# A change to a kernel

A Trainium2 kernel in raw Bass for eight cores. Each change is traced through the code before it is run; then its result is given, and at the end why.

## The inputs

From the reference program:

~~~python
kernel_name = 'mk_decoder_postln_d2_seqx_r8_bf7d46'
~~~

The reference program's inputs, by name, type and shape, before any split over the cores:

~~~text
x: float32 [32, 128, 128]
ctx_1024: float32 [32, 128, 128]
fside_BxSx4_0: float32 [32, 128, 4]
L0_attn_Wq: float32 [128, 128]
L0_attn_bq: float32 [128]
L0_attn_Wk: float32 [32, 128]
L0_attn_bk: float32 [32]
L0_attn_Wv: float32 [32, 128]
L0_attn_bv: float32 [32]
L0_attn_Wo: float32 [128, 128]
L0_attn_bo: float32 [128]
L0_xattn_Wq: float32 [128, 1024]
L0_xattn_Wk: float32 [128, 1024]
L0_xattn_Wv: float32 [128, 1024]
L0_xattn_Wo: float32 [1024, 128]
L0_ffn_switch_w: float32 [128, 8]
L0_ffn_switch_b: float32 [8]
L0_ffn_w1: float32 [8, 128, 512]
L0_ffn_b1: float32 [8, 512]
L0_ffn_w2: float32 [8, 512, 128]
L0_ffn_b2: float32 [8, 128]
L1_attn_w_qkv: float32 [3072, 128]
L1_attn_w_out: float32 [128, 1024]
L1_attn_b_out: float32 [128]
L1_xattn_Wq: float32 [1024, 128]
L1_xattn_bq: float32 [1024]
L1_xattn_Wk: float32 [1024, 128]
L1_xattn_bk: float32 [1024]
L1_xattn_Wv: float32 [1024, 128]
L1_xattn_bv: float32 [1024]
L1_xattn_Wo: float32 [128, 1024]
L1_xattn_bo: float32 [128]
L1_xattn_Wg: float32 [16, 8]
L1_xattn_bg: float32 [16]
L1_ffn_router_w: float32 [128, 8]
L1_ffn_router_b: float32 [8]
L1_ffn_w1: float32 [8, 128, 512]
L1_ffn_b1: float32 [8, 512]
L1_ffn_w2: float32 [8, 512, 128]
L1_ffn_b2: float32 [8, 128]
~~~

## The kernel

This version passes the check below. Parts that the changes do not touch are left out, as marked.

~~~python
from contextlib import ExitStack
import numpy as np
import concourse.bass as bass
from concourse import mybir
F32 = mybir.dt.float32
BF16 = mybir.dt.bfloat16
F32R = mybir.dt.float32r
ALU = mybir.AluOpType
ACT = mybir.ActivationFunctionType
AX = mybir.AxisListType
NCORES = 8
NB = 32 // NCORES
S = 128
D = 128
H = 16
G = 4
HG = H // G
E = 8
F = 512
FC = F // 128
HB = 2
HALVES = NB // HB
TB = HB * S
EPS = 1e-5
CLIP = 1e-6
NEG = -1e30
TWO_PI_HI = 6.28125
# ... lines 28 to 36 stand in the diff
    (("rope", 1), ("geometry", 1)),
    (("rope", 2), ("geometry", 2), ("split0", 0)),
    (("rope", 3), ("cross0", -1), ("geometry", 3), ("split0", 1)),
    (("rope", 4), ("cross0", 0), ("geometry", 4), ("split0", 2)),
    (("rope", 5), ("cross0", 1), ("geometry", 5), ("split0", 3)),
    (("rope", 6), ("cross0", 2), ("geometry", 6)),
    (("cross0", 3), ("experts0", -1), ("geometry", 7)),
    (("cross0", 4), ("geometry", 8), ("experts0", 0)),
    (("cross0", 5), ("experts0", 1), ("values0", 0)),
    (("experts0", 2), ("levels", -1), ("cross1", -3)),
    (("experts0", 3), ("levels", 0)),
    (("levels", 1), ("cross1", -2), ("split1", 0), ("split1", 1)),
    (("levels", 2), ("split1", 2)),
    (("levels", 3), ("values1", 0), ("cross1", -1)),
    (("cross1", 0), ("levels", 4), ("split1", 3)),
    (("cross1", 1),),
    (("cross1", 2),),
    (("cross1", 3), ("experts1", -1)),
    (("cross1", 4), ("experts1", 0)),
    (("cross1", 5), ("experts1", 1)),
    (("experts1", 2),),
    (("experts1", 3),),
)
class Core:
    def __init__(self, nc, stack, dram):
        self.nc, self.stack, self.dram = nc, stack, dram
        self.sems = {}
        self.freed = {}
        self.started = self.sem("constants_set")
        self.stored = self.sem("outputs_stored")
        self.bank = [stack.enter_context(nc.psum_tensor(f"bank{i}", [128, 512], F32)) for i in range(8)]
        self.x_all = self.sb("x_all", [128, NB * D])
        self.xT_all = self.sb("xT_all", [128, NB * S])
        self.cT_all = self.sb("cT_all", [128, NB * S])
        self.logits_all = self.sb("logits_all", [128, NB * E])
        self.ident = self.sb("ident", [128, 128])
        self.half_power = self.sb("half_power", [128, HB])
        self.eps_tile = self.sb("eps_tile", [128, HB])
        self.zeros = self.sb("zeros", [128, 1])
        self.quarter_turn = self.sb("quarter_turn", [128, 1])
        self.half = self.sb("half", [128, 1])
        self.dve_mark = self.sb("dve_mark", [128, 1])
        self.att_wo = self.sb("att_wo", [128, H * 64 // 128, D])
        self.att_w = [self.sb(f"att_w{n}", [128, H * 64]) for n in "qk"]
        with ExitStack() as first:
            self.att_w.append(self.sb("att_wv", [128, H * 64], stack=first))
            self.lev_mem = self.sb("lev_mem", [128, 4 * H * 64], stack=first)
        self.wv_high = self.sb("wv_high", [128, H * 64], F32R)
        self.sb("lev_wqk_place", [128, 2 * H * 64])
        self.wv_low = self.sb("wv_low", [128, H * 64], F32R)
        self.sb("lev_wo_place", [128, H * 64])
        self.lev_w = [self.lev_mem[:, i * H * 64:(i + 1) * H * 64] for i in range(3)]
        self.lev_wo = self.lev_mem[:, 3 * H * 64:4 * H * 64].rearrange("p (c n) -> p c n", n=D)
        self.qT_mem = self.sb("qT_mem", [128, 2, 8 * 192])
        self.kT_mem = self.sb("kT_mem", [128, 2, 8 * 224])
        self.val_mem = self.sb("val_mem", [128, 2, H * 68])
        self.shifted_mem = self.sb("shifted_mem", [128, 2, HG * S])
        self.probs_mem = self.sb("probs_mem", [128, G, HG * S])
        self.ctx_mem = self.sb("ctx_mem", [128, 2, H, 64])
        self.ctxT_mem = self.sb("ctxT_mem", [128, 8, S])
        self.s_x = self.sem("x_loaded")
        self.s_ctx = self.sem("context_loaded")
        self.att_loaded = self.sem("att_weights_loaded")
        self.lev_loaded = self.sem("lev_weights_loaded")
        self.s_wv = self.sem("wv_loaded")
        self.s_wvh = self.sem("wv_high_ready")
        self.s_wvl = self.sem("wv_low_ready")
    def sb(self, name, shape, dt=F32, stack=None):
        return (stack or self.stack).enter_context(self.nc.sbuf_tensor(name, shape, dt))
    def sem(self, name):
        if name not in self.sems:
            self.sems[name] = self.nc.alloc_semaphore(name)
        return self.sems[name]
    def wait_apart(self, v, sem, value):
        v.wait_ge(sem, value)
        v.tensor_copy(self.dve_mark[:, :], self.eps_tile[:, 0:1])
    def take_banks(self, rank, **of):
        self.freed[rank] = {int(name[4:]): told for name, told in of.items()}
        return self.freed, rank
def value_weights(core, layer, old_read=()):
# ... lines 117 to 139 left out
    for bank in banks:
# ... lines 141 to 145 left out
class Geometry:
# ... lines 147 to 151 left out
    def __init__(self, core, emb, scratch):
        NJ, PB, W = self.NJ, self.PB, self.W
        self.core, self.dram, self.emb = core, core.dram, emb
# ... lines 155 to 161 left out
        self.boxes = part(BOXES)
# ... lines 163 to 179 left out
    def load(self, sp):
        sp.dma_start(self.boxes, self.dram["boxes_wide"]).then_inc(self.s_in, 16)
# ... lines 182 to 195 left out
    def gpsimd(self, pool):
        K, pos = self.K, self.pos
        def prepare():
# ... lines 199 to 203 left out
            pool.tensor_scalar(self.size, self.size, 1.0, 1.0, ALU.mult, ALU.add)
            pool.tensor_scalar(self.size_j, self.size_j, 1.0, 1.0, ALU.mult, ALU.add).then_inc(self.s_pre, 1)
            pool.tensor_tensor(lo[0:K], lo[0:K], hi[0:K], ALU.add)
            pool.tensor_tensor(lo_j[0:K], lo_j[0:K], hi_j[0:K], ALU.add).then_inc(self.s_pre, 1)
            pool.wait_ge(self.s_pre, 3)
            pool.tensor_scalar(lo[0:K], lo[0:K], 0.5, 0.0, ALU.mult, ALU.add)
            pool.tensor_scalar(lo_j[0:K], lo_j[0:K], 0.5, 0.0, ALU.mult, ALU.add).then_inc(self.s_pre, 1)
# ... lines 211 to 218 left out
        def angle(q, part):
            t, m, off, n = self.pair(pos, q), self.pair(self.turns, q), self.pair(self.off, q), 7 * q
            if part == 0:
                pool.wait_ge(self.s_log, 2)
                pool.wait_ge(self.s_diff, q + 1)
                pool.tensor_scalar(t, t, 100.0, 0.0, ALU.mult, ALU.add).then_inc(self.s_ang, 1)
                pool.wait_ge(self.s_ang, n + 1)
                pool.tensor_scalar(m, t, float(1 / (2 * np.pi)), MAGIC, ALU.mult, ALU.add).then_inc(self.s_ang, 1)
                pool.wait_ge(self.s_ang, n + 2)
                pool.tensor_scalar(m, m, 1.0, -MAGIC, ALU.mult, ALU.add).then_inc(self.s_ang, 1)
            else:
                for step, turn in enumerate((TWO_PI_HI, TWO_PI_LO)):
                    pool.wait_ge(self.s_ang, n + 3 + 2 * step)
                    pool.tensor_scalar(off, m, -turn, 0.0, ALU.mult, ALU.add).then_inc(self.s_ang, 1)
                    pool.wait_ge(self.s_ang, n + 4 + 2 * step)
                    pool.tensor_tensor(t, t, off, ALU.add).then_inc(self.s_ang, 1)
        def quarter(k, g):
            if (k, g) == (-1, 0):
                prepare()
            for q in range(self.PB):
                if (k, g) == DISTANCE_AT[q]:
                    distance(q)
                for part in range(2):
                    if (k, g) == ANGLE_AT[q][part]:
                        angle(q, part)
        return quarter
    def vector(self, v):
# ... lines 246 to 264 left out
        def quarter(k, g):
# ... lines 266 to 268 left out
            for q in range(self.PB):
                if (k, g) == FLOOR_AT[q]:
                    floor(q)
                elif (k, g) == DIFFERENCE_AT[q]:
                    difference(q)
                elif (k, g) == BOUND_AT[q]:
                    bound(q)
        return quarter
    def scalar(self, act):
# ... lines 278 to 285 left out
        def quarter(k, g):
            if (k, g) == LOG_AT:
                logs()
            elif (k, g) == SINE_AT:
                act.wait_ge(self.s_abs, 2 * self.PB)
                act.activation(self.sines, self.pos, ACT.Sin).then_inc(self.s_feat, 1)
            elif (k, g) == COSINE_AT:
                act.activation(self.cosines, self.cosines, ACT.Sin, bias=self.quarter_turn[:, :], scale=-1.0)\
# ... lines 294 to 296 left out
class Tail:
    def __init__(self, core, st, name, bank, bias=None, router=None, x_ready=None, b0=0, done=0):
        self.core, self.bank, self.bias, self.router, self.x_ready = core, bank, bias, router, x_ready
        self.b0, self.done = b0, done
        self.steps = 3 + (bias is not None)
        sb = lambda n, shape: core.sb(f"{name}{b0}_{n}", shape, stack=st)
        self.res = sb("res", [128, D])
# ... lines 304 to 322 left out
    def residual(self, v, b):
# ... lines 324 to 328 left out
        v.tensor_tensor(self.res[:, :], self.bank[:, 0:D], self.tokens(self.core.x_all, b), ALU.add)\
            .then_inc(self.res_step, 1)
        v.wait_ge(self.res_step, n + 1)
        if self.bias is not None:
            v.tensor_tensor(self.res[:, :], self.res[:, :], self.bias, ALU.add).then_inc(self.res_step, 1)
# ... lines 334 to 337 left out
    def rsqrt(self, pool, b):
        pool.wait_ge(self.res_step, self.before(b + 1))
        pool.tensor_tensor(self.vpe[:, :], self.mv[:, 1:2], self.core.eps_tile[:, 0:1], ALU.add)\
# ... lines 341 to 358 left out
    def move_logits(self, v, b):
        v.wait_ge(self.logits_ready, b + 1)
        lb = b % NB
        v.tensor_tensor(self.core.logits_all[:, lb * E:(lb + 1) * E], self.bank[:, S:S + E], self.router[1],
                        ALU.add).then_inc(self.logits_moved, 1)
# ... lines 364 to 369 left out
def rope_phase(core, st, scratch):
# ... lines 371 to 375 left out
    bank_b, bank_t = core.bank[6], core.bank[7]
# ... lines 377 to 388 left out
    out_w = sb("out_w", [128, 2 * D])
    wo, bias = out_w[:, 0:D], out_w[:, D:2 * D]
# ... lines 391 to 418 left out
    tail = Tail(core, st, "rope", bank_t, bias[:, :], None, lambda b: (core.s_x, 16 * X_LOADS))
    core.take_banks(0, bank0=(s_shift, G * NB), bank1=(s_shift, G * NB), bank2=(s_pT, G * NB), bank3=(s_raw, NB),
                    bank4=(s_mov[0], 2 * NB), bank5=(s_mov[1], NB), bank6=(s_cTm, NB), bank7=(tail.x_moved, NB))
# ... lines 422 to 429 left out
    def tensor(pe):
# ... lines 431 to 483 left out
        def project_out(b):
# ... lines 485 to 487 left out
            pe.matmul(bank_t[:, 0:D], ctxT[:, :], wo[:, :], start=True, stop=True).then_inc(tail.out_ready, 1)
        def turn_x(b):
            pe.wait_ge(tail.res_step, tail.before(b) + 1)
            tail.turn_x(pe, b, bank_t[:, 0:S])
# ... lines 492 to 495 left out
        def quarter(k, g):
# ... lines 497 to 520 left out
            elif g < 2 and 0 <= k - 1 < NB:
# ... lines 522 to 527 left out
    def vector(v):
        def rotate(b):
            v.wait_ge(s_prj[0], 2 * b + 1)
            v.tensor_tensor(z[:, :], bank_j[0][:, 0:192], bqkv[:, :], ALU.add).then_inc(s_mov[0], 1)
# ... lines 532 to 543 left out
            v.tensor_tensor(qpad[:, :, 0:8].rearrange("p (i g) d -> p g i d", g=G),
                            by_group(zc3[:, 0:16, :]), by_group(zs3[:, 0:16, :]), ALU.add)
            v.tensor_tensor(kpad[:, :, 0:8], zc3[:, 16:20, :], zs3[:, 16:20, :], ALU.add).then_inc(s_pad, 1)
# ... lines 547 to 597 left out
    def scalar(act):
# ... lines 599 to 630 left out
        def quarter(k, g):
# ... lines 632 to 638 left out
            if g == 0 and k >= 3:
                tail.move_xT(act, k - 3, bank_t[:, 0:S])
# ... lines 641 to 646 left out
            elif g < 2 and 0 <= k - 1 < NB:
# ... lines 648 to 661 left out
def cross_phase(core, st, layer, x_before, xT_before, router, emb=None, scratch=None,
                fold_after=None, rest_free=None):
    dram = core.dram
    boxes = layer == 1
    w = "x1" if boxes else "x0"
    B0, BEND = NB * layer, NB * (layer + 1)
    HD, CH, FILLS = 64, 8, 3
    SCALE = float(HD) ** -0.5
    sb = lambda n, shape, dt=F32: core.sb(f"cross{layer}_{n}", shape, dt, stack=st)
    sem = lambda n: core.sem(f"cross_{n}")
    bank_s, bank_p, bank_t = core.bank[0:2], core.bank[2], core.bank[6]
    bank_o = core.bank[7 if boxes else 3]
# ... lines 674 to 701 left out
    bias = None
    if boxes:
        KB = 96
        bias = sb("out_bias", [128, D])
# ... lines 706 to 722 left out
        s_bias = sem("bias_step")
        wl += [(bq[:, :], dram["x1_bq"]), (bk[:, :], dram["x1_bk"]), (bv[:, :], dram["x1_bv"]),
               (bias[:, :], broadcast_rows(dram["x1_bo"], 128)),
               (wbox[:, :, :].rearrange("p h j -> p (h j)"), dram["x1_wbox_sel"]),
               (bg_rest[:, :], broadcast_rows(dram["x1_bg"], KB))]
    tail = Tail(core, st, "cross", bank_t, bias[:, :] if boxes else None, (rw[:, :], rb[:, :]), x_before, B0,
                3 * B0)
    before = core.take_banks(
        1 + 3 * layer, bank0=(s_exp, G * BEND), bank1=(s_exp, G * BEND), bank2=(s_pT, G * BEND),
        bank4=(s_mov[1 if boxes else 0], FILLS * BEND), bank6=(tail.logits_moved, BEND),
        **(dict(bank7=(s_cTm, 2 * BEND), bank5=(s_gated, G * NB), bank3=(s_gated, G * NB)) if boxes
           else dict(bank3=(s_cTm, 2 * BEND), bank5=(s_mov[1], FILLS * BEND))))
    def bank_j(b, k):
        return core.bank[5 if k == 1 and (not boxes or b == B0) else 4]
# ... lines 737 to 741 left out
    def load_weights(sp):
# ... lines 743 to 746 left out
        for t, n in zip(core.att_w, "qk" if boxes else "qkv"):
# ... lines 748 to 763 left out
    def tensor(pe):
        def fill(k, b, n):
            if boxes and b > B0 and k == 1:
                pe.wait_ge(s_mov[0], FILLS * b + n + 1)
            elif boxes and b > B0 and (b, n) != (B0 + 1, 0):
                pe.wait_ge(s_mov[1], FILLS * b + n)
            elif b > 0 or n > 0:
                pe.wait_ge(s_mov[k], FILLS * b + n)
        def project(b, part, banks):
# ... lines 773 to 777 left out
            for k in banks:
# ... lines 779 to 786 left out
                elif boxes:
# ... lines 788 to 847 left out
        def project_out(b):
# ... lines 849 to 851 left out
            for c in range(CH):
                mm = pe.matmul(bank_t[:, 0:D], ctxT[:, c, :], wo[:, c, :], start=(c == 0), stop=(c == CH - 1))
            mm.then_inc(tail.out_ready, 1)
        def turn_x(b):
            pe.wait_ge(tail.res_step, tail.before(b) + 1)
            tail.turn_x(pe, b, bank_t[:, 0:S])
        def fold_value_bias():
            pe.wait_ge(s_bias, 1)
            pe.wait_ge(core.att_loaded, 112)
            pe.wait_ge(*fold_after)
            for c in range(CH):
                mm = pe.matmul(bank_t[:, 3 * D:4 * D], bv_wide[:, c, :], wo[:, c, :], start=(c == 0),
                               stop=(c == CH - 1))
            mm.then_inc(s_bias, 1)
        def quarter(k, g):
            b = B0 + k
            now, last, older = 0 <= k < NB, 0 <= k - 1 < NB, k >= 2
# ... lines 869 to 874 left out
            if k == -1:
                if g == 0:
                    pe.wait_ge(s_w, 16 * len(wl))
                    pe.wait_ge(core.s_ctx, 16)
                    pe.wait_ge(core.att_loaded, 112 if boxes else 64)
                    if boxes:
# ... lines 881 to 884 left out
            if k == 0:
                claim(pe, before, *((0, 1), (5, 3) if boxes else (), (2,), ())[g])
            if k == 1:
                claim(pe, before, *((7 if boxes else 3,), (), (), (6,))[g])
            if now and g % 2 == 0:
                scores(b, g)
            if now and boxes and g % 2 == 1:
                box_weights(b, g - 1)
            if k + 1 < NB and boxes and g > 0:
                project(b + 1, g - 1, (1,))
            if last and g % 2 == 0:
# ... lines 896 to 898 left out
            if g >= 2 and now:
                turn_probs(b, g - 2)
            elif g < 2 and last:
                turn_probs(b - 1, g + 2)
            if k + 1 < NB:
                project(b + 1, g, (0,) if boxes else (0, 1))
            if g == 1 and older:
                turn_x(b - 2)
            if g == 3 and last:
                project_out(b - 1)
        return quarter
    def vector(v):
        def empty(b, part):
# ... lines 912 to 920 left out
            if boxes:
                bb = (bq, bk)[part][:, 4:8].rearrange("p (c a) -> p c a", a=1).broadcast_to([128, 4, S])
                v.scalar_tensor_tensor(out=dst, in0=bank_j(b, 1)[:, :].rearrange("p (c n) -> p c n", c=4),
                                       scalar=(SCALE, 1.0)[part], in1=bb, op0=ALU.mult, op1=ALU.add)\
                    .then_inc(s_mov[1], 1)
            else:
                v.tensor_scalar(dst.rearrange("p c n -> p (c n)"), bank_j(b, 1)[:, :], (SCALE, 1.0)[part], None,
                                ALU.mult).then_inc(s_mov[1], 1)
        def gate(b, g):
            lb = b - B0
            v.wait_ge(s_exp, G * b + g + 1)
            if g % 2 == 0:
                v.wait_ge(s_box, 2 * lb + g // 2 + 1)
            for X in range(2):
                p = probs[:, g, :, 64 * X:64 * X + 64]
                box = bank_g[X][:, :].rearrange("p (h n) -> p h n", h=8)[:, g % 2:8:2, :]
                ins = v.scalar_tensor_tensor(out=p, in0=box, scalar=CLIP, in1=p, op0=ALU.max, op1=ALU.mult)
            ins.then_inc(s_gated, 1)
            v.wait_ge(s_gated, G * lb + g + 1)
            v.tensor_reduce(sums[:, g, :], probs[:, g, :, :], AX.X, ALU.add).then_inc(s_sum, 1)
        def largest(b, g):
            t = G * b + g
            v.wait_ge(s_scores, t + 1)
            if t >= 2:
                v.wait_ge(s_exp, t - 1)
            v.tensor_reduce(top[:, g % 2, :], bank_s[g % 2][:, :].rearrange("p (h n) -> p h n", h=HG), AX.X, ALU.max,
                            negate=True).then_inc(s_top, 1)
        def normalise_probs(b, g):
            t = G * b + g
            if boxes:
                gate(b, g)
                v.wait_ge(s_sum, G * (b - B0) + g + 1)
            else:
                v.wait_ge(s_exp, t + 1)
            v.reciprocal(inv[:, g, :], sums[:, g, :]).then_inc(s_inv, 1)
            v.wait_ge(s_inv, t + 1)
            v.tensor_tensor(probs[:, g, :, :], probs[:, g, :, :], inv[:, g, :].rearrange("p (h a) -> p h a", a=1)
                            .broadcast_to([128, HG, S]), ALU.mult).then_inc(s_norm, 1)
        def move_context(b, half):
            v.wait_ge(s_ctx, 2 * b + half + 1)
            if half == 0 and b > B0:
                v.wait_ge(tail.out_ready, b)
            v.tensor_copy(ctxT[:, 4 * half:4 * half + 4, :].rearrange("p c n -> p (c n)"), bank_o[:, :])\
                .then_inc(s_cTm, 1)
        def split_box_bias():
            v.wait_ge(s_w, 16 * len(wl))
            v.tensor_scalar(bq[:, :], bq[:, :], SCALE, None, ALU.mult).then_inc(s_bq, 1)
            v.memset(ones[:, :], 1.0).then_inc(s_bg, 1)
            v.memset(bg_wide[:, :, :], 0.0).then_inc(s_bg, 1)
            n = 2
            for part in range(3):
                v.tensor_copy(bg_part[:, part, :], bg_rest[:, :]).then_inc(s_bg, 1)
                n += 1
                v.wait_ge(s_bg, n)
                if part < 2:
                    v.tensor_tensor(bg_rest[:, :], bg_rest[:, :], bg_part[:, part, :], ALU.subtract)\
                        .then_inc(s_bg, 1)
                    n += 1
                    v.wait_ge(s_bg, n)
            for part in range(3):
                r = 32 * part
                v.tensor_copy(bg_wide[r:r + 1, :, :], bg_part[r:r + 1, part, :].rearrange("p (h n) -> p h n", n=1)
                              .broadcast_to([1, H, 64])).then_inc(s_bg, 1)
        def quarter(k, g):
            b = B0 + k
            now, last, older = 0 <= k < NB, 0 <= k - 1 < NB, k >= 2
            if k == -3:
                if g == 1:
                    split_box_bias()
                return
            if k == -2:
                if g == 1:
                    v.tensor_copy(bv_wide[:, :, :], bv[:, :].rearrange("p (c a) -> p c a", a=1)
                                  .broadcast_to([128, CH, 128])).then_inc(s_bias, 1)
                elif g == 3:
                    v.wait_ge(s_bias, 2)
                    v.tensor_tensor(bias[:, :], bias[:, :], bank_t[:, 3 * D:4 * D], ALU.add).then_inc(s_bias, 1)
                return
            if k == -1:
                if g == 0:
                    v.wait_ge(s_w, 16 * len(wl))
                    if boxes:
                        v.wait_ge(s_bq, 1)
# ... lines 1004 to 1009 stand in the diff
            if g == 0 and older:
                tail.residual(v, b - 2)
            if k + 1 < NB and boxes and g > 0:
                empty(b + 1, g - 1)
            if g == 1 and older:
# ... lines 1015 to 1024 stand in the diff
                empty(b + 1, g)
        return quarter
    def scalar(act):
        def empty(b, part, k=0):
            if part == 3:
                return
            par = b % 2
            act.wait_ge(s_prj[k], FILLS * b + part + 1)
            if part == 2:
                act.activation(val[:, par, 8 * k:8 * k + 8, 0:HD],
                               bank_j(b, k)[:, :].rearrange("p (h d) -> p h d", d=HD), ACT.Copy)\
                    .then_inc(s_mov[k], 1)
                return
            dst = (qT, kT)[part]
            if not boxes:
                act.activation(dst[:, par, 0:4, :].rearrange("p c n -> p (c n)"), bank_j(b, k)[:, :], ACT.Copy,
                               scale=(SCALE, 1.0)[part]).then_inc(s_mov[k], 1)
                return
            for c in range(4):
                ins = act.activation(dst[:, par, 4 * k + c, :], bank_j(b, k)[:, c * S:(c + 1) * S], ACT.Identity,
                                     bias=(bq, bk)[part][:, 4 * k + c:4 * k + c + 1], scale=(SCALE, 1.0)[part])
            ins.then_inc(s_mov[k], 1)
        def move_probs(b, g):
            act.wait_ge(s_turn, G * b + g + 1)
            if b > 0:
                act.wait_ge(s_ctx, 2 * (b - 1) + g // 2 + 1)
            h0 = head(g, 0)
            act.activation(probsT[:, h0:h0 + 7:2, :], bank_p[:, :].rearrange("p (h n) -> p h n", h=HG), ACT.Copy)\
                .then_inc(s_pT, 1)
        def exponentials(b, g):
            t = G * b + g
            act.wait_ge(s_top, t + 1)
            if t >= G:
                act.wait_ge(s_turn, t - 3)
            for i in range(HG):
                at, minus_top = bank_s[g % 2][:, i * S:(i + 1) * S], top[:, g % 2, i:i + 1]
                if boxes:
                    ins = act.activation(probs[:, g, i, :], at, ACT.Exp, bias=minus_top)
                else:
                    ins = act.activation(probs[:, g, i, :], at, ACT.Exp, bias=minus_top,
                                         accum_out=sums[:, g, i:i + 1])
            ins.then_inc(s_exp, 1)
        def move_context(b, half):
            act.wait_ge(s_ctx, 2 * b + half + 1)
            if half == 0 and b > B0:
                act.wait_ge(tail.out_ready, b)
            act.activation(ctxT[:, 4 * half:4 * half + 4, :].rearrange("p c n -> p (c n)"), bank_o[:, :],
                           ACT.Copy).then_inc(s_cTm, 1)
        def quarter(k, g):
            b = B0 + k
            now, last, older = 0 <= k < NB, 0 <= k - 1 < NB, k >= 2
            if k <= -2:
                if (k, g) == (-3, 2):
                    act.wait_ge(*rest_free)
                    act.activation(c_parts[0][:, :], core.cT_all[:, :], ACT.Copy).then_inc(s_ch, 1)
                return
            if k == -1:
                if g == 0:
                    act.wait_ge(s_w, 16 * len(wl))
                    if boxes:
                        act.wait_ge(s_bq, 1)
                empty(B0, g)
                if boxes:
                    empty(B0, g, 1)
                return
            if now and boxes:
                exponentials(b, g)
            if g >= 2 and now:
                move_probs(b, g - 2)
            elif g < 2 and last:
                move_probs(b - 1, g + 2)
            if now and not boxes:
                exponentials(b, g)
            if k + 1 < NB:
                empty(b + 1, g)
            if last and boxes and g % 2 == 0:
                move_context(b - 1, g // 2)
            if g == 1 and older:
                tail.move_xT(act, b - 2, bank_t[:, 0:S])
        return quarter
# ... lines 1105 to 1118 left out
class Experts:
    GATE_STEPS, GATE_EXP = (9, 18), (2, 8)
    def __init__(self, core):
        self.core = core
# ... lines 1123 to 1126 left out
        self.w2 = sb("experts_w2", [128, E, FC, D])
        self.b1 = sb("experts_b1", [128, 2, E, FC])
        self.b2 = sb("experts_b2", [128, E * D])
# ... lines 1130 to 1133 left out
        self.acc = sb("experts_acc", [128, 2, HB, D])
# ... lines 1135 to 1160 left out
        self.s_bias = sem("bias_added")
# ... lines 1162 to 1209 left out
    def layer(self, layer, tail, tail_batches):
        core = self.core
# ... lines 1212 to 1214 left out
        STEPS = E * HALVES
        before = core.take_banks(2 + 3 * layer, bank0=(self.s_a, FC * STEPS * (layer + 1)),
                                 bank1=(self.s_a, FC * STEPS * (layer + 1)),
                                 **{f"bank{n}": (self.s_acc, STEPS * (layer + 1)) for n in at_y})
# ... lines 1219 to 1230 left out
        def tensor(pe):
# ... lines 1232 to 1246 left out
            def values(i):
# ... lines 1248 to 1251 left out
                for t in range(HB):
                    for c in range(FC):
                        mm = pe.matmul(y_half(i)[:, t * D:(t + 1) * D], self.hid[:, i % 2, c, t * S:(t + 1) * S],
                                       self.w2[:, e, c, :], start=(c == 0), stop=(c == FC - 1))
                mm.then_inc(self.s_y, 1)
            def quarter(k, g):
                tile, e, i = step_of(k, g)
                first, last = i % STEPS == 0, i % STEPS == STEPS - 1
# ... lines 1260 to 1268 left out
                if last:
                    values(i)
            return quarter
        def scalar(act):
# ... lines 1273 to 1281 left out
            def quarter(k, g):
# ... lines 1283 to 1293 left out
                elif e == E - 1 and i % STEPS < STEPS - 1:
                    high(tile + 1)
                for c in range(FC):
                    act.wait_ge(self.s_h, 2 * i + c // 2 + 1)
                    act.activation(self.hid[:, i % 2, c, :], hidden_chunk(c), func,
                                   bias=self.b1[:, layer, e, c:c + 1]).then_inc(self.s_a, 1)
# ... lines 1300 to 1302 left out
        def vector(v):
# ... lines 1304 to 1307 left out
            def choose(tile, part):
# ... lines 1309 to 1331 left out
                if part == 0:
# ... lines 1333 to 1337 left out
                    if top2:
                        did(v.scalar_tensor_tensor(out=t_b[:, :, :], in0=gates, scalar=NEG, in1=lg, op0=ALU.mult,
                                                   op1=ALU.add))
                        did(v.tensor_reduce(m_c[:, :], t_b[:, :, :], AX.X, ALU.max))
                        step(v.tensor_tensor(m_d[:, :], m_c[:, :], m_a[:, :], ALU.subtract))
                elif not top2:
                    v.wait_ge(self.s_gexp, tile + 1)
                    did(v.tensor_reduce(m_c[:, :], t_b[:, :, :], AX.X, ALU.add))
                    did(v.reciprocal(m_c[:, :], m_c[:, :]))
                    did(v.tensor_tensor(gates, gates, wide(m_c), ALU.mult))
                else:
                    first_of_largest(t_b[:, :, :], m_c, t_c[:, :, :])
                    v.wait_ge(self.s_gexp, tile + 1)
                    did(v.tensor_scalar(m_a[:, :], m_e[:, :], 1.0, None, ALU.add))
# ... lines 1352 to 1355 left out
                    did(v.tensor_tensor(gates, gates, t_c[:, :, :], ALU.add))
            def add_bias(tile, e):
# ... lines 1358 to 1361 left out
                for t in range(HB):
                    at = self.acc[:, tile % 2, t, :]
                    from_ = tokens(core.x_all, tile)[:, t * D:(t + 1) * D] if e == 0 else at
                    ins = v.scalar_tensor_tensor(out=at, in0=self.b2[:, e * D:(e + 1) * D],
                                                 scalar=self.gates[:, tile % 2, t, e:e + 1], in1=from_,
                                                 op0=ALU.mult, op1=ALU.add)
                ins.then_inc(self.s_bias, 1)
            def add_expert(i):
# ... lines 1370 to 1372 left out
                v.wait_ge(self.s_bias, i + 1)
                for t in range(HB):
                    at = self.acc[:, tile % 2, t, :]
                    ins = v.scalar_tensor_tensor(out=at, in0=y_half(i)[:, t * D:(t + 1) * D],
                                                 scalar=self.gates[:, tile % 2, t, e:e + 1], in1=at,
                                                 op0=ALU.mult, op1=ALU.add)
                ins.then_inc(self.s_acc, 1)
            def normalise(tile):
# ... lines 1381 to 1389 left out
                for t in range(HB):
                    ins = v.tensor_scalar(tokens(core.x_all, tile)[:, t * D:(t + 1) * D],
# ... lines 1392 to 1394 left out
            def quarter(k, g):
                tile, e, i = step_of(k, g)
                first, last = i % STEPS == 0, i % STEPS == STEPS - 1
# ... lines 1398 to 1405 left out
                if e == E - 1 and not last:
# ... lines 1407 to 1412 left out
                if last:
                    add_expert(i)
                    normalise(tile)
                elif e == E - 1:
                    choose(tile + 1, 0)
            return quarter
        def gpsimd(pool):
            def inverse_deviation(tile):
                pool.wait_ge(self.s_norm, 2 * tile + 2)
                pool.tensor_tensor(self.vpe[:, :], self.mv[:, :, 1], core.eps_tile[:, :], ALU.add)\
# ... lines 1423 to 1436 left out
def levels_phase(core, st, x_before):
# ... lines 1438 to 1446 left out
    bank_o, bank_t = core.bank[0:2], core.bank[7]
# ... lines 1448 to 1455 left out
    bias = sb("bias", [128, D])
# ... lines 1457 to 1490 left out
    wl = [(bias[:, :], broadcast_rows(dram["a1_bo"], 128)),
# ... lines 1492 to 1494 left out
    tail = Tail(core, st, "levels", bank_t, bias[:, :], None, x_before)
    SETS = 7
    COARSE_STEPS = 5
    before = core.take_banks(3, bank0=(s_norm, G * NB), bank1=(s_norm, G * NB), bank2=(s_shift, 2 * NB),
                             bank3=(s_shift, 2 * NB), bank4=(s_mov[0], FILLS * NB), bank5=(s_mov[1], FILLS * NB),
                             bank6=(tail.x_moved, NB), bank7=(tail.res_step, tail.before(NB)))
# ... lines 1501 to 1511 left out
        bank = bank_j[f % 2]
# ... lines 1513 to 1516 left out
    def tensor(pe):
        def turn_in(b):
# ... lines 1519 to 1521 left out
            pe.transpose(bank_x[:, (b % 2) * S:(b % 2 + 1) * S], core.x_all[:, b * D:(b + 1) * D],
# ... lines 1523 to 1526 left out
                pe.wait_ge(core.sem("cross_bias_step"), 3)
# ... lines 1528 to 1588 left out
        def turn_context(b, half):
# ... lines 1590 to 1594 left out
            for c in range(4 * half, 4 * half + 4):
                mm = pe.transpose(bank_t[:, (c % 4) * S:(c % 4 + 1) * S],
# ... lines 1597 to 1599 left out
        def project_out(b):
            pe.wait_ge(s_cTm, 2 * (b + 1))
            for c in range(CH):
                mm = pe.matmul(bank_t[:, 0:D], ctxT[:, c, :], wo[:, c, :], start=(c == 0), stop=(c == CH - 1))
            mm.then_inc(tail.out_ready, 1)
        def quarter(k, g):
            more = k + 1 < NB
            if k == -1:
# ... lines 1608 to 1613 left out
                elif g == 2:
                    project(0, 0, 1, 2, 3)
                elif g == 3:
                    project(0, 4, 5)
                return
            if k == NB:
# ... lines 1620 to 1622 left out
                elif g == 1:
                    project_out(k - 1)
                elif g == 2:
# ... lines 1626 to 1645 left out
            elif g == 1:
# ... lines 1647 to 1649 left out
                elif more:
# ... lines 1651 to 1659 left out
            elif g == 2:
# ... lines 1661 to 1689 left out
    def scalar(act):
# ... lines 1691 to 1710 left out
        def move_context(b, half):
            act.wait_ge(s_cT, 2 * b + half + 1)
            act.activation(ctxT[:, 4 * half:4 * half + 4, :].rearrange("p c n -> p (c n)"), bank_t[:, :], ACT.Copy)\
                .then_inc(s_cTm, 1)
        def quarter(k, g):
            if k == -1:
# ... lines 1717 to 1719 left out
                elif g == 2:
                    high(0)
                    empty(0, 0, 1, 2, 3)
                elif g == 3:
                    empty(0, 4, 5)
                return
            if k == NB:
# ... lines 1727 to 1729 left out
                elif g == 2:
# ... lines 1731 to 1745 left out
            elif g == 1:
# ... lines 1747 to 1749 left out
                elif k < NB - 1:
# ... lines 1751 to 1755 left out
            elif g == 2:
# ... lines 1757 to 1766 left out
    def vector(v):
# ... lines 1768 to 1771 left out
        def shift(b, X):
# ... lines 1773 to 1776 left out
            for level, scale in enumerate((1.0, level_scale[:, 0:1])):
                ins = v.scalar_tensor_tensor(
                    out=sc[:, level], in0=scores[:, level], scalar=scale,
                    in1=mask[:, level:level + 1, :].broadcast_to([128, 8, 32]), op0=ALU.mult, op1=ALU.add)
# ... lines 1781 to 1787 left out
        def spread(b, X):
# ... lines 1789 to 1799 left out
            v.tensor_tensor(f4, f4, far.broadcast_to([96, 8, 8, 4]), ALU.add).then_inc(s_fine, 1)
# ... lines 1801 to 1804 left out
        def scale_context(b, X):
# ... lines 1806 to 1813 left out
            v.tensor_reduce(inv[:, :], sums[:, :, :], AX.X, ALU.add).then_inc(s_sum, 1)
# ... lines 1815 to 1822 left out
        def quarter(k, g):
            if k == -1:
# ... lines 1825 to 1834 left out
                elif g == 3:
                    v.wait_ge(s_set, SETS)
                return
            if k == NB:
                if g == 0:
                    tail.normalise(v, k - 2)
                elif g == 1:
                    tail.residual(v, k - 1)
                elif g == 2:
# ... lines 1844 to 1852 left out
            elif g == 1:
# ... lines 1854 to 1859 left out
            elif g == 2:
# ... lines 1861 to 1868 left out
    def gpsimd(pool):
        def coarse(b, k):
# ... lines 1871 to 1876 left out
            pool.tensor_tensor(t[:, :, 0:PAIRS], x[:, :, 0:2 * PAIRS:2], x[:, :, 1:2 * PAIRS:2], ALU.add)\
                .then_inc(s_pool, 1)
            pool.wait_ge(s_pool, n + 1)
            pool.tensor_tensor(t[:, :, PAIRS:COARSE], t[:, :, p0:p0 + 32:2], t[:, :, p0 + 1:p0 + 32:2], ALU.add)\
# ... lines 1881 to 1884 left out
        def place(b, X):
            pool.wait_ge(s_fineT, 2 * b + X + 1)
            pool.tensor_tensor(probsT[0:32, X, :, 33:64:2], fineT[0:32, X, :, 0:16],
                               core.zeros[0:32, :].rearrange("p (a n) -> p a n", a=1).broadcast_to([32, 8, 16]),
                               ALU.add)
            pool.tensor_copy(probsT[0:64, X, :, 67:128:4], fineT[0:64, X, :, 16:32]).then_inc(s_placed, 1)
        def quarter(k, g):
            if k == -1:
# ... lines 1893 to 1896 left out
                elif g == 2:
                    coarse(0, 0)
                elif g == 3:
# ... lines 1900 to 1910 left out
            elif g == 2:
# ... lines 1912 to 1923 left out
        core = Core(nc, stack, dram)
# ... lines 1925 to 2027 left out
def host_arrays(x, ctx_1024, fside_BxSx4_0, **w):
# ... lines 2029 to 2033 left out
    c = {"x": x.transpose(1, 0, 2).reshape(S, -1), "xT": x.transpose(2, 0, 1).reshape(D, -1),
         "ctxT": ctx.transpose(2, 0, 1).reshape(D, -1)}
# ... lines 2036 to 2073 left out
def kernel(**inputs):
# ... lines 2075 to 2078 left out
    for core in range(NCORES):
# ... lines 2080 to 2083 left out
    out = nc.dram_tensor("out_x", (NB, S, D), F32, kind="ExternalOutput").ap()
# ... lines 2085 to 2088 left out
~~~

## The check

Each version is built for the chip and then run in the instruction-level simulator with its race detector on. The run must end, and the outputs must be finite and agree with the reference within bounds. A version can fail by a data race, a semaphore race, a deadlock, NaN or inf, wrong values, a read of memory that it has not written, or a refusal by the build. The simulator fills memory that was never written with NaN and refuses most reads of bytes that still belong to an earlier tile. The race detector takes semaphore waits and drains, with what follows from them, as order. Queue order serves between TensorE's matmuls and transposes, except in the row-tile case below; on another engine it does not order a compute instruction's write after an earlier compute instruction's read, whatever the distance. It also counts as data races, when nothing orders them, two engines on one PSUM bank and 32-partition quadrant, reads included; two matmuls from different row tiles of one tiling mode into one bank and quadrant; and two Pool instructions in which different Q7 cores both read or both write the same 16 partitions, the cores being counted from each operand's start partition. A wait on an engine's compute instruction covers its earlier compute instructions. Most reads of SBUF or PSUM bytes last written under another tensor's name are refused, padding included.

## Change 1, to the kernel above

~~~diff
--- before.py
+++ after.py
@@ -28,9 +28,9 @@
 TWO_PI_LO = 2 * np.pi - 6.28125
 MAGIC = 1.5 * 2.0 ** 23
 ANGLE_MAX = 3.1415925
-DISTANCE_AT, FLOOR_AT, LOG_AT = ((0, 1), (0, 3)), ((0, 3), (1, 1)), (3, 1)
-DIFFERENCE_AT, ANGLE_AT = ((3, 2), (3, 3)), (((3, 3), (4, 0)), ((4, 2), (5, 0)))
-BOUND_AT, SINE_AT, COSINE_AT = ((5, 0), (6, 0)), (7, 3), (8, 0)
+DISTANCE_AT, FLOOR_AT, LOG_AT = ((3, 0), (3, 2)), ((3, 3), (4, 1)), (4, 2)
+DIFFERENCE_AT, ANGLE_AT = ((4, 3), (5, 0)), (((5, 0), (5, 1)), ((5, 3), (6, 1)))
+BOUND_AT, SINE_AT, COSINE_AT = ((6, 0), (6, 3)), (7, 3), (8, 0)
 SCHEDULE = (
     (("rope", -1), ("geometry", -1)),
     (("rope", 0), ("geometry", 0)),
@@ -1004,6 +1004,13 @@
                 if not boxes:
                     empty(B0, g)
                 return
+            def normalise_previous():
+                if now and g > 0:
+                    normalise_probs(b, g - 1)
+                elif last and g == 0:
+                    normalise_probs(b - 1, 3)
+            if not boxes:
+                normalise_previous()
             if now and g % 2 == 0:
                 largest(b, g)
                 largest(b, g + 1)
@@ -1015,10 +1022,11 @@
                 tail.normalise(v, b - 2)
             if g == 2 and older:
                 tail.move_logits(v, b - 2)
-            if now and g > 0:
-                normalise_probs(b, g - 1)
-            elif last and g == 0:
-                normalise_probs(b - 1, 3)
+            if boxes:
+                normalise_previous()
+            if boxes and (k, g) == (1, 2):
+                v.wait_ge(s_bias, 2)
+                v.tensor_tensor(bias[:, :], bias[:, :], bank_t[:, 3 * D:4 * D], ALU.add).then_inc(s_bias, 1)
             if last and not boxes and g % 2 == 0:
                 move_context(b - 1, g // 2)
             if k + 1 < NB and not boxes:
~~~

### Trace

1. The hunks, in order.
 - Hunk 1 moves the Geometry steps: distance to (3,0) and (3,2), floor to (3,3) and (4,1), log to (4,2), difference to (4,3) and (5,0), angle to (5,0)/(5,1) and (5,3)/(6,1), bound to (6,0) and (6,3). Sine and cosine stay. The semaphores involved include s_diff, s_log, s_ang and s_abs.
 - Hunk 2 puts the `normalise_probs` calls in `normalise_previous()` and runs it before `largest` in layer 0 (probs, inv, s_inv, s_norm).
 - Hunk 3 keeps the late position for boxes. It adds at cross1 (1,2) a wait `s_bias >= 2`, a read of bank 6 columns 384:512, a write of `bias`, and an increment of s_bias.

2. Hunk 1: is any producer placed after its consumer? Pool order is distance(0) at (3,0), distance(1) at (3,2), angle(0) at (5,0) and (5,1), angle(1) at (5,3) and (6,1). `angle` counts from n = 7q: q=0 makes 3 increments in part 0 and 4 in part 1, total 7, before q=1 starts at n=7. Floors follow distances, and the log at (4,2) follows the second floor at (4,1). difference(0) at (4,3) precedes angle(0), which waits `s_log, 2` and `s_diff, 1`.

3. At (5,0) DVE runs difference(1) while Pool runs angle(0); angle(0) needs only s_diff 1, already issued at (4,3). angle(1) at (5,3) needs 2, issued at (5,0). bound(0) at (6,0) follows (5,1), and bound(1) at (6,3) follows (6,1). The sine at (7,3) waits `s_abs, 2 * self.PB`, after both. No cycle appears. The bodies of distance, floor, difference, logs and bound are left out, so their scratch sharing is not visible.

4. Hunk 2, layer 0: can the earlier normalise block `largest`? First trip, k=0 g=0: neither branch runs (now but g=0, last false), and largest(0,0), largest(0,1) issue. At (0,1), normalise_probs(0,0) waits s_exp 1; ACT needs s_top 1, from (0,0). At (0,2), normalise_probs(0,1) waits s_exp 2, needing s_top 2, also from (0,0); then largest(0,2) and largest(0,3) run.

5. Middle trip, k=1 g=0: normalise_probs(0,3) waits s_exp 4. ACT issued that exponential at (0,3), and it needs s_top 4 from (0,2). At (1,2), normalise_probs(1,1) waits s_exp 6. ACT at (1,1) first does move_probs(0,3), which needs turn_probs(0,3) at PE (1,1), fed by the normalise at DVE (1,0). Then exponentials(1,1) needs s_top 6 from (1,0). At k=4 g=0, normalise_probs(3,3) waits s_exp 16, whose top came at (3,2). Nothing it awaits lies behind it on DVE, so the reorder does not deadlock.

6. Hunk 3, semaphore counts. `s_bias` gets 1 from the bv_wide copy at (-2,1), 2 from PE's `mm.then_inc(s_bias, 1)` in fold_value_bias, and 3 from the existing DVE add at (-2,3). That existing block, `elif g == 3: ... v.tensor_tensor(bias[:, :], bias[:, :], bank_t[:, 3 * D:4 * D], ALU.add)`, is not removed. The new add makes 4. Levels waits `core.sem("cross_bias_step"), 3`, which the old add still meets. The wait for 2 has long been met at (1,2), so it orders nothing recent.

7. What value results? bias becomes bo + P after the first add, then gains bank 6 columns 384:512 again. If those columns still hold P = bv·wo, bias is bo + 2P. If levels wrote them meanwhile, something else is added. Either way the residual add from (2,0) on uses a changed bias. Whether levels overwrites columns 384:512 is left out. The value fault needs only a nonzero addend.

8. Is the new bank 6 read ordered after earlier users? SCHEDULE puts levels 4 in the row before cross1 1. At (1,2) DVE has just run normalise_probs(5,1), whose gate waits `s_exp, G * b + g + 1` = 22, from ACT at (1,1). That wait covers ACT's earlier levels reads of bank 6, and through them the PE writes that they awaited. This side closes.

9. Is it ordered before the next writer? At (1,3) PE does `claim(pe, before, ... (6,))`, which waits on the levels user of bank 6, `tail.x_moved, NB`, an ACT counter. Then `project_out(b - 1)` for b-1 = 4 writes `bank_t[:, 0:D]` in bank 6, all four quadrants. Does any PE wait by then cover the DVE add at (1,2)?

10. PE waits available at (1,3):
 - turn_probs(5,1) can need the normalise of (5,1), which is issued just before the add.
 - box_weights(5,2) can need gate(5,1), also before it.
 - project(6,2,(1,)) uses fill with b > B0 and k == 1: s_mov[0] >= 18+2+1 = 21, ACT's part-2 empty at (1,2).
 - project_out needs context copies, made by ACT's move_context(4,0) at (1,0) and (4,1) at (1,2).

 ACT's own DVE waits up to there are `s_top` for largest(5,2) at DVE (1,2), before the add. Even s_top 24 for (5,3) is from that same earlier pair.

11. The first DVE increments after the add are its own s_bias 4, on which no printed PE line waits, and (1,3)'s empty(6,2) and normalise_probs(5,2). The latter feeds turn_probs(5,2) at (2,0). empty(6,2) waits for PE's own part-2 projection at (1,3), and no printed wait ahead of project_out(4) uses its increment. The row ("cross1", 1) holds no other phase that could supply a wait.

12. So a DVE read of bank 6 at (1,2) and a PE write of bank 6 at (1,3) have no order between them. Disjoint columns do not help: the Trainium skill (PSUM — Partial Sum Buffer) says that two engines on one bank and quadrant collide whatever the columns. Some body lines of turn_probs, box_weights and project_out are left out, but their data needs end at DVE instructions before the add.

13. Operand legality: one PSUM input, two SBUF operands in the same fp32 tile, [128,128]. This is legal and matches the earlier add's shape. In-place bias is elementwise.

14. Weighing: hunks 1 and 2 keep their dependencies as far as printed. Hunk 3 leaves two faults. The bank 6 conflict between the late DVE add and project_out(4) is met first, during cross1 k=1; the doubled bias would show only in the outputs, as wrong values. The forecast is a data race on PSUM bank 6, with wrong values behind it.

Verdict before the run: it fails with a data race (chance of passing: 4 in 100).

### Result

The version failed with a data race.

~~~text
PsumBankConflict: PSUM bank conflict (core 0): PE WRITE(bank6) and the earlier DVE READ(bank6) both use PSUM bank 6, partitions 0-31, and nothing orders them: the earlier instruction is DVE instruction #532 and engine PE is only synchronized with DVE instructions through #531.
Prior Instruction I-5138 : DVE TensorTensor wait:S[cross_bias_step]>=2 out=[dt.float32@cross1_out_bias_set:[[128, 128], [1, 128]]] in=[dt.float32@cross1_out_bias_set:[[128, 128], [1, 128]], dt.float32@bank6_set+384:[[512, 128], [1, 128]]] op=AluOpType.add  update:S[cross_bias_step]++1
Current Instruction I-2422 :  PE Matmult wait:S[cross_contextT_ready]>=10 out=[dt.float32@bank6_set:[[512, 128], [1, 128]]] in=[dt.float32@att_wo_set:[[1024, 128], [1, 128]], dt.float32@ctxT_mem_set:[[1024, 128], [1, 128]]] start_tensor_calc=True stop_tensor_calc=False tile_size=(128, 128) tile_position=(0, 0) 
~~~

## Trying a fix

Steps 9 to 12 found it: DVE #532 is the added bias add, PE's order reaches only #531, and project_out(4) waits cross_contextT_ready >= 10. Step 6's add at (-2,3) already supplies the third s_bias count that levels awaits, so the late duplicate is the fault and goes.

~~~diff
--- before.py
+++ after.py
@@ -1025,7 +1025,4 @@
             if boxes:
                 normalise_previous()
-            if boxes and (k, g) == (1, 2):
-                v.wait_ge(s_bias, 2)
-                v.tensor_tensor(bias[:, :], bias[:, :], bank_t[:, 3 * D:4 * D], ALU.add).then_inc(s_bias, 1)
             if last and not boxes and g % 2 == 0:
                 move_context(b - 1, g // 2)
~~~

Without the late read, bank 6 passes from levels to cross1 as in the passing kernel, and s_bias ends at 3, which satisfies the printed levels wait. The bias gains the folded value once. The moved Geometry steps and the early layer 0 normalise stay. The remaining risk is shared scratch in the left-out Geometry bodies; the reported conflict in layer 1 suggests, without proving, that those steps had already run cleanly. Chance of passing: 91 in 100.

The patched version passed the check.

The pass confirms that, with the late add gone, nothing else in the moved Geometry steps and the early layer 0 normalise fails the check; the two were tested together, and the version was not run on a chip. The patch cures the fault, adds no wait and gives up only the late add. A PE wait for the fourth count of `s_bias` before `project_out(4)` would have ordered the read but left the second add into `bias` in place.

## Why change 1 failed

The rule that decides is in the check's text: two engines on one PSUM bank and quadrant need an order, reads included. The PSUM page agrees, whatever the columns. The add at (-2,3) is protected by PE's `pe.wait_ge(core.sem("cross_bias_step"), 3)` in levels, before the change and after it. The late add makes the fourth count, which that wait does not cover, and PE's order with DVE ended one instruction before it when `project_out(4)` wrote the bank.

On hardware the results could be wrong if the accesses overlap: the page reports `PSUM_COLLISION` and wrong reads.

The trace in hindsight. Steps 9 to 12 decided the case and hold.

Steps 9 and 12 leaned on left-out bodies (`claim`, `turn_probs`, `box_weights`); the first result settles that none of them orders the add. Steps 2 and 3 left Geometry's unseen bodies open. The patched version keeps those new positions, so they pass the check. It also keeps the early layer 0 normalise of steps 4 and 5, which bears out their finding of no deadlock.

The second fault of steps 6 and 7, the duplicated bias add, is absent from the patched version. Its wrong values were never seen in a run, because the first run stopped at the race.

To carry over. When an added or duplicated step reads a PSUM bank, find the accesses of other engines to the same bank and quadrant before and after it, reads included, and the wait or chain of waits that orders each with this very instruction, even if the columns are disjoint. Also check whether the original step still stands, so that an in-place add does not run twice.
